# A change to a kernel

A Trainium2 kernel in raw Bass for eight cores. Each change is traced through the code before it is run; then its result is given, and at the end why.

## The inputs

The reference program's inputs, by name, type and shape, before any split over the cores:

~~~text
L0_attn_hidden_states: float32 [1, 2048, 128]
L0_attn_Wq: float32 [128, 128]
L0_attn_bq: float32 [128]
L0_attn_Wk: float32 [128, 128]
L0_attn_bk: float32 [128]
L0_attn_Wv: float32 [128, 128]
L0_attn_bv: float32 [128]
L0_attn_Wo: float32 [128, 128]
L0_attn_bo: float32 [128]
L0_attn_rel_W: float32 [3, 256]
L0_attn_rel_b: float32 [3]
L0_attn_logical_bias: float32 [16, 3]
L0_attn_gate_W: float32 [16, 128]
L0_attn_gate_b: float32 [16]
L0_ffn_Wr1: float32 [128, 64]
L0_ffn_br1: float32 [64]
L0_ffn_ln_scale: float32 [64]
L0_ffn_ln_bias: float32 [64]
L0_ffn_Wr2: float32 [64, 8]
L0_ffn_br2: float32 [8]
L0_ffn_W1: float32 [8, 128, 1024]
L0_ffn_b1: float32 [8, 1024]
L0_ffn_W2: float32 [8, 512, 128]
L0_ffn_b2: float32 [8, 128]
~~~

## The kernel

This version passes the check below. Parts that the changes do not touch are left out, as marked.

~~~python
from contextlib import ExitStack
from dataclasses import dataclass
import concourse.bass as bass
from concourse import mybir
F32 = mybir.dt.float32
F16 = mybir.dt.float16
I32 = mybir.dt.int32
ALU = mybir.AluOpType
ACT = mybir.ActivationFunctionType
AX_X = mybir.AxisListType.X
P = 128
NCORES = 8
S, D = 2048, 128
H, HD = 16, 8
# ... lines 15 to 17 left out
NS = 512
FC = S // NS
CT = NS // P
GROUPS, SIDES, GH = 4, 2, 2
SIDE = P // SIDES
PIECE = GH * HD
LOW_QUERIES, SHIFT_ROW, LOW_KEYS = PIECE, 2 * PIECE, 3 * PIECE
SHIFT_ROWS = 2 * GH
SHIFT_UNIT = 32.0
UQ = P // GH
UNITS = OWN // UQ
# ... lines 29 to 35 left out
HALVES = 2
# ... lines 37 to 39 left out
VG, VH = 4, 2
VP = H // VH
VW = VH * HD + 1
# ... lines 43 to 50 left out
FIRST = [("ident", P), ("wkC", D), ("bkC", 1), ("wqS", GROUPS * P),
         ("bqS", GROUPS), ("qmask", 1), ("zmask", GH), ("relI", 3), ("relJ", 3), ("gateT", 2 * H), ("relb", 3),
         ("gateb", H), ("gateb2", HPS), ("bias", 3 * BH)]
LATER = [("wvT", D), ("woT", GH * D), ("bv", VP * HD), ("bo", D), ("diag", IB), ("wr1", R1), ("br1", R1), ("lns", R1), ("lnb", R1),
         ("wr2", E), ("br2", E), ("b2", D), ("before", E * E), ("b1", E * 2 * FT)]
AT, n = {}, 0
for _name, _w in FIRST + LATER:
    AT[_name] = slice(n, n + _w)
# ... lines 59 to 62 left out
def build(nc, x, consts, w1, w2, out):
# ... lines 64 to 66 left out
    with ctx:
        def sb(name, shape, dt, c=ctx):
            return c.enter_context(nc.sbuf_tensor(name, shape, dt))
        def sem(name, c=ctx):
            return c.enter_context(nc.semaphore(name))
        psS = ctx.enter_context(nc.psum_tensor("psS", [P, 2, 2 * NS], F32))
        psO = ctx.enter_context(nc.psum_tensor("psO", [P, NS], F32))
        psM = ctx.enter_context(nc.psum_tensor("psM", [P, 2, NS], F32))
        psX = ctx.enter_context(nc.psum_tensor("psX", [P, NS], F32))
        banks = [psS[:, 0, 0:NS], psS[:, 0, NS:], psS[:, 1, 0:NS], psS[:, 1, NS:],
                 psO[:, :], psM[:, 0, :], psM[:, 1, :], psX[:, :]]
# ... lines 78 to 108 left out
def variance_and_bits(nc, dve, done, eps, g, t):
    variance_with_eps(nc, done, eps, g, slice(t, t + 1))
# ... lines 111 to 137 left out
def layer(nc, sb, sem, g):
    C, xs, banks, cst = g["C"], g["xs"], g["banks"], g["cst"]
    psS, psO, psM, psX = g["psS"], g["psO"], g["psM"], g["psX"]
    stats, mv, rstd, offset = g["stats"], g["mv"], g["rstd"], g["offset"]
    p_dram, a_dram, w1, w2, out = g["p_dram"], g["a_dram"], g["w1"], g["w2"], g["out"]
    with ExitStack() as ctx:
# ... lines 144 to 147 left out
        V = sb("V", [P, T, H // VH, VW], F32, ctx)
# ... lines 149 to 151 left out
        zm = sb("zm", [P, GH], F16, ctx)
        qum = sb("qum", [P, GROUPS, OWN], F16, ctx)
        qud = sb("qud", [P, GROUPS, OWN], F16, ctx)
        qb = sb("qb", [P, UNITS, GROUPS, GH, UQ], F16, ctx)
# ... lines 156 to 182 left out
        osb = sb("osb", [P, VH * P], F32, ctx)
        den = sb("den", [P, VH, VG], F32, ctx)
        att = sb("att", [P, VP, HD], F32, ctx)
        attT = sb("attT", [VP * HD, GH, P], F32, ctx)
# ... lines 187 to 209 left out
        names = ["first", "later", "bn", "rs", "xn", "xn_act", "tr", "xt", "kc", "kh", "kl", "units", "w_small", "w_q",
# ... lines 211 to 213 left out
                 "exps", "av", "osb", "o_ps", "den", "att", "attb", "aT_ps", "aT", "y_ps", "bo", "y", "st",
# ... lines 215 to 220 left out
        for half in range(HALVES):
            s[f"k_in{half}"] = sem(f"a_k_in{half}", ctx)
            for w in range(P // UQ):
                for v in range(SIDES):
                    s[f"st_in{half}{w}{v}"] = sem(f"a_st_in{half}{w}{v}", ctx)
                    if half:
                        s[f"st_late{half}{w}{v}"] = sem(f"a_st_late{half}{w}{v}", ctx)
        for w in range(P // UQ):
# ... lines 229 to 233 left out
        UB = UQ // IB // SIDES
        ST_INS = 16 * 2
        QSCALE = float(HD) ** -0.5
# ... lines 237 to 248 left out
        def cols(c):
            return slice(c * NS, (c + 1) * NS)
        def unit(n):
            return divmod(n, P // UQ)
        def relation_sums(t, c):
            half, at = divmod(c, FC // HALVES)
            return prob[:, t, half, :, at * NS:(at + 1) * NS]
# ... lines 256 to 259 left out
        WHOLE = slice(0, CW)
        QUARTERS = (slice(0, NS), slice(NS, CW))
        def place(t, c, cols=None):
            return 2 * (0 if (t, c) == (0, 0) else 3 + c if t == 1 else 1 + QUARTERS.index(cols))
        max_banks = (psM[:, 0, :], psM[:, 1, :], psX[:, :])
# ... lines 265 to 268 left out
        with nc.Block() as block:
            @block.sync
            def _(sp):
# ... lines 272 to 275 left out
                def stack_keys(half):
                    sp.wait_ge(s["kl"], 2 * (half + 1))
                    here = slice(half * CW, (half + 1) * CW)
                    for first, part in ((0, kh), (LOW_QUERIES, kh), (LOW_KEYS, kl)):
                        for v in range(SIDES):
                            sp.dma_start(kst[v * SIDE + first:v * SIDE + first + PIECE, :, here],
                                         part[v * SIDE:(v + 1) * SIDE, here]).then_inc(s[f"k_in{half}"], 16)
                def stack_probabilities(t, c, cols=WHOLE, landed="st_in"):
# ... lines 284 to 286 left out
                    if (t, c) == (0, 1):
                        for half in range(HALVES):
                            sp.wait_ge(s[f"k_in{half}"], K_INS)
# ... lines 290 to 294 left out
                    for w in range(P // UQ):
                        mine = slice(w * UQ, (w + 1) * UQ)
                        sp.dma_start(p_dram[k, mine, :, cols], pp[mine, k % 2, :, cols]).then_inc(s[f"p_out{w}"], 16)
                    for w in range(P // UQ):
                        mine = slice(w * UQ, (w + 1) * UQ)
# ... lines 300 to 311 left out
                    for v in range(SIDES):
                        sp.wait_ge(s[f"{landed}{c}{P // UQ - 1}{v}"], ST_INS * (t + 1))
# ... lines 314 to 327 left out
                def load_w1(e):
# ... lines 329 to 337 left out
                    for half in range(2):
                        if half:
                            sp.wait_ge(s[f"w1_in{e % 2}"], 16 * (2 * (e // 2) + 1))
                        here = slice(half * F, (half + 1) * F)
# ... lines 342 to 358 left out
            def _(pool):
# ... lines 360 to 365 left out
                nc.gpsimd.tensor_tensor(wnat[:, 0:2], C("relI")[:, 0:2], C("relI")[:, 2:3].to_broadcast([P, 2]),
                                        ALU.subtract).then_inc(s["w_nat"], 1)
                nc.gpsimd.tensor_copy(wnat[:, 2:], C("gateT")).then_inc(s["w_nat"], 1)
                nc.gpsimd.tensor_tensor(drb[:, :], C("relb")[:, 0:2], C("relb")[:, 2:3].to_broadcast([P, 2]),
                                        ALU.subtract).then_inc(s["w_nat"], 1)
                J = C("relJ")
                nc.gpsimd.tensor_tensor(dJ[:, 0:2], J[:, 0:2], J[:, 2:3].to_broadcast([P, 2]), ALU.subtract).then_inc(s["w_small"], 1)
                nc.gpsimd.tensor_tensor(dJ[:, 2:3], J[:, 1:2], J[:, 0:1], ALU.subtract).then_inc(s["w_small"], 1)
                L = C("bias").rearrange("p (r h) -> p r h", h=BH)
                nc.gpsimd.tensor_tensor(dL[:, 0:2, :], L[:, 0:2, :], L[:, 2:3, :].to_broadcast([P, 2, BH]),
# ... lines 376 to 386 left out
                nc.gpsimd.memset(V[:, :, :, VW - 1:VW], 1.0).then_inc(s["v_ones"], 1)
# ... lines 388 to 390 left out
                def diagonal(n):
                    t, w = unit(n)
                    blocks = slice(n * UB, (n + 1) * UB)
                    rows = slice(w * UB * H, (w + 1) * UB * H)
                    nc.gpsimd.tensor_tensor(
                        acur[:, t, rows, :],
                        ast[:, blocks, :].rearrange("p b (h a) -> p (b h) a", a=1).to_broadcast([P, UB * H, IB]),
                        diag[:, :].rearrange("p (a i) -> p a i", a=1).to_broadcast([P, UB * H, IB]),
# ... lines 399 to 412 left out
                def highs(t, c):
                    for w in range(P // UQ):
# ... lines 415 to 418 left out
                def queries(n):
                    full = [P, GROUPS, GH, UQ]
                    mine = qud[:, :, n * UQ:(n + 1) * UQ]
                    nc.gpsimd.tensor_tensor(qb[:, n], mine.rearrange("p g (a i) -> p g a i", a=1).to_broadcast(full),
                                            zm[:, :].rearrange("p (a z b) -> p a z b", a=1, b=1).to_broadcast(full),
# ... lines 424 to 428 left out
                for r in range(2):
                    nc.gpsimd.tensor_tensor(gated[:, :, r, :], gate, dL[:, r:r + 1, 0:H].to_broadcast([P, QT, H]),
                                            ALU.mult).then_inc(s["gate"], 1)
                nc.gpsimd.tensor_tensor(gtop[:, :, :], gate2, dL[:, 2:3, H:].to_broadcast([P, UNITS, HPS]),
                                        ALU.mult).then_inc(s["gate"], 1)
                pool.wait_ge(s["gate"], 3)
                for t in range(QT):
                    twice = gated[:, t, :, :].rearrange("p r (a h) -> p r a h", a=1).to_broadcast([P, 2, 2, H])
                    nc.gpsimd.tensor_copy(gparts[:, 0, t], twice).then_inc(s["gparts"], 1)
                for t in range(QT):
                    twice = gated[:, t, :, :].rearrange("p r (a h) -> p r a h", a=1).to_broadcast([P, 2, 2, H])
# ... lines 440 to 459 left out
                nc.gpsimd.tensor_tensor(xs[:, 0:QT, :], xs[:, 0:QT, :],
                                        C("bo").rearrange("p (a d) -> p a d", a=1).to_broadcast([P, QT, D]),
# ... lines 462 to 486 left out
            def _(act):
                act.dma_start(cst[:, 0:N_FIRST], g["consts"][:, 0:N_FIRST]).then_inc(s["first"], 16)
                act.preload_act_table_set("natural_log_exp_and_others")
                def root(c):
                    rough_root(nc, act, s["rs"], g, slice(CT * c, CT * (c + 1)), ROOT_STEPS * c)
                def normalize(c):
                    act.wait_ge(s["rs"], ROOT_STEPS * (c + 1))
                    for t in range(CT * c + ON_DVE, CT * (c + 1)):
                        nc.scalar.activation(xn[:, t, :], xs[:, t, :], ACT.Identity, bias=offset[:, t:t + 1],
                                             scale=rstd[:, t:t + 1]).then_inc(s["xn_act"], 1)
# ... lines 497 to 529 left out
                def probabilities(t, c, cols=WHOLE):
                    for step in (logarithm, probability, highs):
                        for r in range(2):
                            step(t, c, r, cols)
                def values(c):
                    act.wait_ge(s["v_ps"], c + 1)
                    nc.scalar.copy(V[:, CT * c:CT * (c + 1), :, 0:VW - 1],
                                   banks[VALUES[c % 2]].rearrange("p (t g n) -> p t g n", t=CT, g=H // VH)).then_inc(s["v"], 1)
                root(0)
                normalize(0)
                root(1)
                tokens(0)
                normalize(1)
# ... lines 543 to 545 left out
                normalize(2)
                root(3)
                normalize(3)
# ... lines 549 to 570 left out
                def top_columns(n):
# ... lines 572 to 574 left out
                    for z in range(GH):
                        half = slice(z * UQ, (z + 1) * UQ)
                        nc.scalar.activation(
                            shpad[half, :, :].rearrange("p g (v r) -> p g v r", v=SIDES)[:, :, :, SHIFT_ROW + GH + z],
                            gtop[half, n, :].rearrange("p (g v) -> p g v", v=SIDES), ACT.Copy,
                            scale=-1.0).then_inc(s["sh_top"], 1)
                def shift_rows(n):
# ... lines 582 to 584 left out
                    nc.scalar.activation(qb[row:row + SHIFT_ROWS, n].rearrange("p g z i -> p (g z i)"),
                                         psX[row:row + SHIFT_ROWS, :], ACT.Copy,
# ... lines 587 to 598 left out
                def copy_outputs(n):
# ... lines 600 to 602 left out
                    nc.scalar.copy(osb[:, :], psO[:, 0:VH * P]).then_inc(s["osb"], 1)
                def copy_transposed(n):
                    t, w = unit(n)
                    act.wait_ge(s["aT_ps"], n + 1)
                    if n >= 2 and w == 0:
                        act.wait_ge(s["y_ps"], t)
                    nc.scalar.copy(attT[:, :, w * UQ:(w + 1) * UQ],
                                   psX[0:VP * HD, 2 * P:3 * P].rearrange("p (z i) -> p z i", z=GH)).then_inc(s["aT"], 1)
                def copy_tokens(t):
                    act.wait_ge(s["xt2_ps"], t + 1)
                    nc.scalar.copy(xT2[:, t, :], banks[ROUTE[t]][:, 0:P]).then_inc(s["xt2"], 1)
                    act.wait_ge(s["xt2"], t + 1)
                    nc.scalar.copy(xp[:, 0, t, :], xT2[:, t, :]).then_inc(s["x_hi"], 1)
                def column_root(roots):
                    rough_root(nc, act, s[roots], g, slice(0, 1))
                def router_gelu(t):
                    if t == 0:
                        act.wait_ge(s["h0"], 9)
                        nc.scalar.activation(hu[:, :], hu[:, :], ACT.Exp, scale=-2.0 * GELU_SCALE).then_inc(s["gelu_exp"], 1)
                    else:
                        act.wait_ge(s["h1"], 6)
                        nc.scalar.activation(hg[:, 1, :], hr[:, 1, :], ACT.Gelu_apprx_tanh).then_inc(s["hg1"], 1)
                def copy_hidden(t):
                    act.wait_ge(s["hT_ps"], t + 1)
                    nc.scalar.copy(hT[:, t, :], banks[ROUTE[t]][0:R1, 2 * P:3 * P]).then_inc(s["hT"], 1)
                def sigmoid(t):
                    act.wait_ge(s[f"r{t}"], 10)
                    f, scale = ((ACT.Exp, -1.0), (ACT.Tanh, 0.5))[t]
                    nc.scalar.activation(apart[:, t, :], apart[:, t, :], f, scale=scale).then_inc(s["sig"], 1)
                def gelu(n):
                    t, e, ft, _ = hidden(n)
                    act.wait_ge(s["x2ps"], n + 1)
                    if n == 0:
                        act.wait_ge(s["b1_sc"], 2)
                    if n >= PACE:
                        act.wait_ge(s["hd"], n - PACE + 1)
                    nc.scalar.activation(G[:, n % PACE, :], banks[X2_BANKS[n % PACE]][:, 0:P], ACT.Gelu_apprx_tanh,
                                         bias=b1s[:, e, FT + ft:FT + ft + 1], scale=1.0 / WSCALE).then_inc(s["gl"], 1)
                shift_rows(0)
                top_columns(1)
                pieces = [(step, 1, c, r) for c in range(HALVES) for step in (logarithm, probability) for r in range(2)]
                beside = dict(zip((2, 4, 6, 8, 10, 12, 14, 17), pieces))
                beside.update({ROUTE_AT["copy_tokens"]: (copy_tokens, 0), ROUTE_AT["router_gelu"]: (router_gelu, 0),
                               ROUTE_AT["copy_hidden"]: (copy_hidden, 0), ROUTE_AT["sigmoid"]: (sigmoid, 0),
                               ROUTE_AT["token_statistics"] + 1: (column_root, "rs0"),
                               ROUTE_AT["router_statistics"] + 1: (column_root, "hrs0")})
                for k in range(STEPS):
                    n, j = divmod(k, T)
                    exps(k)
                    if n > 0 and j == 0:
# ... lines 653 to 665 stand in the diff
                          LAST_AT["router_gelu"]: router_gelu, LAST_AT["copy_hidden"]: copy_hidden,
                          LAST_AT["sigmoid"]: sigmoid}
                for n in range(HIDDEN):
                    gelu(n)
                    if n in beside:
                        beside[n](UNITS - 1 if n == LAST_AT["copy_transposed"] else QT - 1)
            @block.vector
            def _(dve):
                def statistics(c):
                    dve.wait_ge(s[f"x{c}"], 16)
                    tiles = range(CT * c, CT * (c + 1))
                    for t in tiles:
                        nc.vector.bn_stats(stats[:, t, :], xs[:, t, :]).then_inc(s["bn"], 1)
                    for i, t in enumerate(tiles):
                        dve.wait_ge(s["bn"], 2 * CT * c + i + 1)
                        nc.vector.bn_aggr(mv[:, t, :], stats[:, t, :]).then_inc(s["bn"], 1)
                    if c > 0:
                        dve.wait_ge(s["rs"], ROOT_STEPS * (c - 1) + 1)
                    dve.wait_ge(s["bn"], 2 * CT * (c + 1))
                    return slice(CT * c, CT * (c + 1))
                def normalize(c):
                    tiles = slice(CT * c, CT * (c + 1))
                    dve.wait_ge(s["rs"], ROOT_STEPS * c + 6)
                    nc.vector.scalar_tensor_tensor(offset[:, tiles], mv[:, tiles, 0], -1.0, rstd[:, tiles], ALU.mult,
                                                   ALU.mult).then_inc(s["rs"], 1)
                    for t in range(CT * c, CT * c + ON_DVE):
                        nc.vector.tensor_scalar(xn[:, t, :], xs[:, t, :], mv[:, t, 0:1], rstd[:, t:t + 1],
                                                ALU.subtract, ALU.mult).then_inc(s["xn"], 1)
                def root(c):
                    newton_root(nc, dve, s["rs"], g, slice(CT * c, CT * (c + 1)), ROOT_STEPS * c)
                def low_keys(c):
                    dve.wait_ge(s["kh"], c + 1)
                    nc.vector.scalar_tensor_tensor(kl[:, cols(c)], banks[KEYS[c]], C("bkC"), kh[:, cols(c)], ALU.add,
                                                   ALU.subtract).then_inc(s["kl"], 1)
                tiles = statistics(0)
                variance_with_eps(nc, s["rs"], LN_EPS, g, tiles)
                for c in range(FC):
                    if c + 1 < FC:
                        tiles = statistics(c + 1)
                    if c == 3:
                        low_keys(0)
                    root(c)
                    normalize(c)
                    if c + 1 < FC:
                        variance_with_eps(nc, s["rs"], LN_EPS, g, tiles)
                low_keys(1)
                dve.wait_ge(s["w_small"], 4)
                nc.vector.scalar_tensor_tensor(dL[:, 2, :], dL[:, 0, :], 0.0, dL[:, 1, :], ALU.max, ALU.max).then_inc(s["w_top"], 1)
# ... lines 714 to 716 left out
                nc.vector.tensor_tensor(alpha[:, :, :], nat[:, :, 0:2],
                                        drb[:, :].rearrange("p (a n) -> p a n", a=1).to_broadcast([P, QT, 2]),
                                        ALU.add).then_inc(s["nat"], 1)
                nc.vector.tensor_tensor(gate, nat[:, :, 2:],
                                        C("gateb").rearrange("p (a n) -> p a n", a=1).to_broadcast([P, QT, H]),
                                        ALU.add).then_inc(s["nat"], 1)
                nat2 = banks[NATURAL][:, P:P + UNITS * HPS].rearrange("p (n h) -> p n h", n=UNITS)
                nc.vector.tensor_tensor(gate2, nat2,
                                        C("gateb2").rearrange("p (a n) -> p a n", a=1).to_broadcast([P, UNITS, HPS]),
                                        ALU.add).then_inc(s["nat"], 1)
                dve.wait_ge(s["nat"], 1)
                nc.vector.tensor_scalar(turn[:, :, 0:2], alpha[:, :, :], -1.0, None, ALU.mult).then_inc(s["turn"], 1)
                nc.vector.tensor_tensor(turn[:, :, 2], alpha[:, :, 1], alpha[:, :, 0], ALU.subtract).then_inc(s["turn"], 1)
                nc.vector.tensor_tensor(turn[:, :, 3], alpha[:, :, 0], alpha[:, :, 1], ALU.subtract).then_inc(s["turn"], 1)
                for gr in range(GROUPS):
                    dve.wait_ge(s["qum"], gr // 2 * 2 + 2)
                    nc.vector.scalar_tensor_tensor(qud[:, gr, :], banks[OWN_QUERIES[gr // 2]][:, gr % 2 * OWN:(gr % 2 + 1) * OWN],
                                                   bqs[:, gr:gr + 1], qum[:, gr, :], ALU.add,
                                                   ALU.subtract).then_inc(s["qud"], 1)
                def sums(c):
                    dve.wait_ge(s["ex"], EXPS * c + 4)
                    a = relation_sums(0, c)
                    nc.vector.tensor_tensor(a, a, ex[:, 0, c % 2, :, :], ALU.add).then_inc(s["add0"], 1)
                    dve.wait_ge(s["add0"], c + 1)
                    nc.vector.tensor_scalar(a, a, CAP, None, ALU.min).then_inc(s["sum0"], 1)
                def cap(c):
                    dve.wait_ge(s["add_last"], c - FC // HALVES + 1)
                    a = relation_sums(0, c)
                    nc.vector.tensor_scalar(a, a, CAP, None, ALU.min).then_inc(s["sum0"], 1)
                def maxima(lo, hi):
                    for m in range(lo, min(hi, MAXS)):
                        dve.wait_ge(s["mxs"], m + 1)
                        nc.vector.reduce_max(mx[:, m:m + 1], psM[:, m % 2, :], AX_X).then_inc(s["mxused"], 1)
                def maximum(job):
                    if job.first:
                        dve.wait_ge(s["sh"], GH * job.unit)
                    dve.wait_ge(s["mxs"], job.done)
                    nc.vector.reduce_max(mx[:, job.m:job.m + 1], max_banks[job.bank], AX_X).then_inc(s["mxused"], 1)
                def shift(n):
                    dve.wait_ge(s["mxused"], MAXS * (n + 1))
                    dve.wait_ge(s["zero_sh"], 1)
                    if n > 0:
                        dve.wait_ge(s["sh_ps"], n)
                    for z in range(GH):
                        half = slice(z * UQ, (z + 1) * UQ)
                        nc.vector.tensor_reduce(
                            shpad[half, :, :].rearrange("p g (v r) -> p g v r", v=SIDES)[:, :, :, SHIFT_ROW + z],
                            mx[half, :].rearrange("p (c g v) -> p g v c", c=FC, v=SIDES), AX_X, ALU.max,
                            negate=True).then_inc(s["sh"], 1)
                def shift_rows(n):
                    dve.wait_ge(s["sh_ps"], n + 1)
                    dve.wait_ge(s["qb"], n + 1)
# ... lines 769 to 790 stand in the diff
                    nc.vector.tensor_tensor(xs[:, t, :], xs[:, t, :], psX[:, 3 * P:], ALU.add).then_inc(s["y"], 1)
                    dve.wait_ge(s["y"], t + 1)
                    nc.vector.bn_stats(stats[:, t, :], xs[:, t, :]).then_inc(s["st"], 1)
                def token_statistics(t):
                    dve.wait_ge(s["st"], t + 1)
                    nc.vector.bn_aggr(mv[:, t, :], stats[:, t, :]).then_inc(s[f"ag{t}"], 1)
                    dve.wait_ge(s[f"ag{t}"], 1)
                    if t == 0:
                        variance_with_eps(nc, s["rs0"], LN_EPS, g, slice(0, 1))
                    else:
                        variance_and_bits(nc, dve, s[f"rs{t}"], LN_EPS, g, t)
                def token_root(t):
                    guess_root(nc, dve, s[f"rs{t}"], g, t)
                def normalize_tokens(t):
                    dve.wait_ge(s[f"rs{t}"], ROOTED_STEPS[t])
                    nc.vector.tensor_scalar(xn2[:, t, :], xs[:, t, :], mv[:, t, 0:1], rstd[:, t:t + 1],
                                            ALU.subtract, ALU.mult).then_inc(s["xn2"], 1)
                def low_tokens(t):
                    dve.wait_ge(s["x_hi"], t + 1)
                    nc.vector.tensor_tensor(xp[:, 1, t, :], xT2[:, t, :], xp[:, 0, t, :], ALU.subtract).then_inc(s["x_lo"], 1)
                def router_statistics(t):
                    dve.wait_ge(s["h_ps"], t + 1)
                    done = s[f"h{t}"]
                    nc.vector.tensor_tensor(hr[:, t, :], banks[ROUTE[t]][:, P:P + R1], C("br1"), ALU.add).then_inc(done, 1)
                    dve.wait_ge(done, 1)
                    nc.vector.bn_stats(stats[:, t, :], hr[:, t, :]).then_inc(done, 1)
                    dve.wait_ge(done, 2)
                    dve.wait_ge(s["xn2"], t + 1)
                    nc.vector.bn_aggr(mv[:, t, :], stats[:, t, :]).then_inc(done, 1)
                def router_variance(t):
                    dve.wait_ge(s[f"h{t}"], 3)
                    if t == 0:
                        variance_with_eps(nc, s["hrs0"], ROUTER_EPS, g, slice(0, 1))
                    else:
                        variance_and_bits(nc, dve, s[f"hrs{t}"], ROUTER_EPS, g, t)
                def router_root(t):
                    guess_root(nc, dve, s[f"hrs{t}"], g, t)
                def normalize_router(t):
                    done, h = s[f"h{t}"], hr[:, t, :]
                    dve.wait_ge(s[f"hrs{t}"], ROOTED_STEPS[t])
                    nc.vector.tensor_scalar(h, h, mv[:, t, 0:1], rstd[:, t:t + 1], ALU.subtract, ALU.mult).then_inc(done, 1)
                    dve.wait_ge(done, 4)
                    nc.vector.tensor_tensor(h, h, C("lns"), ALU.mult).then_inc(done, 1)
                    dve.wait_ge(done, 5)
                    nc.vector.tensor_tensor(h, h, C("lnb"), ALU.add).then_inc(done, 1)
                def before_gelu():
                    done, h = s["h0"], hr[:, 0, :]
# ... lines 838 to 843 left out
                def after_gelu():
# ... lines 845 to 848 left out
                    nc.vector.reciprocal(hu[:, :], hu[:, :]).then_inc(done, 1)
                    dve.wait_ge(done, 11)
                    nc.vector.tensor_tensor(hg[:, 0, :], hr[:, 0, :], hu[:, :], ALU.mult).then_inc(s["hg0"], 1)
                def rank(t):
# ... lines 853 to 858 left out
                    mine = l.rearrange("p (e a) -> p e a", a=1).to_broadcast([P, E, E])
                    other = l.rearrange("p (a e) -> p a e", a=1).to_broadcast([P, E, E])
# ... lines 861 to 866 left out
                    nc.vector.tensor_tensor(flat(same), flat(same), C("before"), ALU.mult).then_inc(done, 1)
# ... lines 868 to 877 left out
                def compare(t):
# ... lines 879 to 882 left out
                    nc.vector.scalar_tensor_tensor(apart[:, t, :], l, 2.0, row[:, t:t + 1].to_broadcast([P, E]), ALU.mult,
                                                   ALU.subtract).then_inc(done, 1)
                def weigh(t):
                    done, a = s[f"r{t}"], apart[:, t, :]
                    dve.wait_ge(s["sig"], t + 1)
                    if t == 0:
                        nc.vector.tensor_scalar(a, a, 1.0, CAP, ALU.add, ALU.min).then_inc(done, 1)
                        dve.wait_ge(done, 11)
                        nc.vector.reciprocal(a, a).then_inc(done, 1)
# ... lines 892 to 898 left out
                    dve.wait_ge(s["wT_ps"], t + 1)
                    nc.vector.tensor_copy(wtT[:, t, :], banks[ROUTE[t]][0:E, 0:P]).then_inc(s["wT"], 1)
                def add_b2(t):
                    dve.wait_ge(s["b2_ps"], t + 1)
                    if t > 0:
                        dve.wait_ge(s["acc"], B2_BEFORE)
                    nc.vector.tensor_tensor(xs[:, t, :], xs[:, t, :], banks[ROUTE[t]][:, 2 * P:3 * P], ALU.add).then_inc(s["b2_in"], 1)
                def gated_hidden(n):
                    t, e, ft, to = hidden(n)
                    dve.wait_ge(s["x1ps"], n + 1)
                    dve.wait_ge(s["gl"], n + 1)
                    if ft == 0 and to >= 2:
                        dve.wait_ge(s["yps"], to - 1)
                    nc.vector.scalar_tensor_tensor(hid[:, to % 2, ft, :], banks[X1_BANKS[n % PACE]][:, 0:P],
                                                   b1s[:, e, ft:ft + 1], G[:, n % PACE, :], ALU.add,
                                                   ALU.mult).then_inc(s["hd"], 1)
                def gather(to):
                    t, e = divmod(to, E)
                    dve.wait_ge(s["yps"], to + 1)
                    if e == 0:
                        dve.wait_ge(s["wd"], t + 1)
                    if to in (0, B2_BEFORE):
                        dve.wait_ge(s["b2_in"], t + 1)
                    else:
                        dve.wait_ge(s["acc"], to)
                    nc.vector.scalar_tensor_tensor(xs[:, t, :], banks[SUM_BANK][:, 0:P], down_wts[:, t, e:e + 1], xs[:, t, :],
                                                   ALU.mult, ALU.add).then_inc(s["acc"], 1)
                sums(0)
                low_keys(2)
                low_keys(3)
                maxima(0, 2)
                sums(1)
                maxima(2, CAP_AT[0])
                cap(2)
                maxima(CAP_AT[0], CAP_AT[1])
                cap(3)
                maxima(CAP_AT[1], MAXS)
                shift(0)
                shift_rows(0)
                dve.wait_ge(s["v"], FC)
                nc.vector.memset(psO[:, :], 0.0).then_inc(s["zero_o"], 1)
                for k in range(STEPS):
                    n, j = divmod(k, T)
                    if n + 1 < UNITS and j == SHIFT_AT:
                        shift(n + 1)
                    for job in MAXIMA_AT[k]:
                        maximum(job)
# ... lines 946 to 952 stand in the diff
                        token_statistics(0)
                    if k == ROUTE_AT["token_root"]:
                        improve_column(nc, dve, s["rs0"], g, 0)
                    if k == ROUTE_AT["normalize_tokens"]:
                        normalize_tokens(0)
                    if k == ROUTE_AT["low_tokens"]:
                        low_tokens(0)
                    if k == ROUTE_AT["router_statistics"]:
                        router_statistics(0)
                        router_variance(0)
                    if k == ROUTE_AT["normalize_router"]:
                        improve_column(nc, dve, s["hrs0"], g, 0)
                        normalize_router(0)
                        before_gelu()
                    if k == ROUTE_AT["after_gelu"]:
                        after_gelu()
                    if k == ROUTE_AT["rank"]:
                        rank(0)
                        count(0)
                        choose(0)
                        compare(0)
                    if k == ROUTE_AT["weigh"]:
                        weigh(0)
                copy_weights(0)
                add_b2(0)
                last = QT - 1
                beside = {LAST_AT["residual"]: residual, LAST_AT["token_statistics"]: token_statistics,
                          LAST_AT["token_root"]: token_root, LAST_AT["normalize_tokens"]: normalize_tokens,
                          LAST_AT["low_tokens"]: low_tokens, LAST_AT["router_statistics"]: router_statistics,
                          LAST_AT["router_variance"]: router_variance, LAST_AT["router_root"]: router_root,
                          LAST_AT["normalize_router"]: normalize_router, LAST_AT["rank"]: rank, LAST_AT["count"]: count,
                          LAST_AT["choose"]: choose, LAST_AT["compare"]: compare, LAST_AT["weigh"]: weigh,
                          LAST_AT["copy_weights"]: copy_weights, LAST_AT["add_b2"]: add_b2}
                for n in range(HIDDEN):
                    t, e, ft, to = hidden(n)
                    gated_hidden(n)
                    if n == LAST_AT["normalize"]:
                        normalize(UNITS - 1)
                    if n in beside:
                        beside[n](last)
                    if ft == FT - 2 and to > 0:
                        gather(to - 1)
                gather(QT * E - 1)
            @block.tensor
            def _(pe):
                pe.wait_ge(s["first"], 16)
                def tokens(c):
# ... lines 1000 to 1012 left out
                def natural():
# ... lines 1014 to 1017 left out
                    for n in range(UNITS):
                        for z in range(GH):
                            ins = nc.tensor.matmul(banks[NATURAL][z * UQ:(z + 1) * UQ, P + n * HPS:P + (n + 1) * HPS],
                                                   xT[:, n * UQ:(n + 1) * UQ],
# ... lines 1022 to 1047 left out
                def max_product(n, m, out):
                    c, gr, v = max_of(m)
                    side = slice(v * SIDE, (v + 1) * SIDE)
# ... lines 1051 to 1067 left out
                def shift_transpose(n):
# ... lines 1069 to 1071 left out
                    pe.wait_ge(s["sh"], GH * (n + 1))
                    pe.wait_ge(s["sh_top"], GH * (n + 1))
                    for gr in range(GROUPS):
                        ins = nc.tensor.transpose(psX[:, gr * P:(gr + 1) * P], shpad[:, gr, :], C("ident"))
# ... lines 1076 to 1078 left out
                def bias(k, block, v, own):
# ... lines 1080 to 1083 left out
                    side, b, at = slice(rows * SIDE, rows * SIDE + ROWS), w * UB + block, (SIDES * block + rows) * IB
# ... lines 1085 to 1116 left out
                def product(k, gr, v):
                    n, j = divmod(k, T)
                    side = slice(v * SIDE, (v + 1) * SIDE)
# ... lines 1120 to 1149 left out
                def times_v(k):
# ... lines 1151 to 1154 left out
                    for a in range(VP // VG):
                        for r in range(VG):
                            at = a * VG + r
                            ins = nc.tensor.matmul(psO[32 * r:32 * r + VW, a * P:(a + 1) * P], V[:, j, at, :],
# ... lines 1159 to 1161 left out
                def outputs(n):
# ... lines 1163 to 1165 left out
                    for a in range(VP // VG):
                        ins = nc.tensor.transpose(psX[:, a * P:(a + 1) * P], osb[:, a * P:(a + 1) * P], C("ident"))
                    ins.then_inc(s["o_ps"], 1)
                def out_transpose(n):
                    pe.wait_ge(s["attb"], n + 1)
                    nc.tensor.transpose(psX[0:VP * HD, 2 * P:3 * P], att[:, :, :].rearrange("p h d -> p (h d)"),
                                        C("ident")).then_inc(s["aT_ps"], 1)
                def out_project(t):
                    pe.wait_ge(s["aT"], 2 * (t + 1))
                    wo = C("woT").rearrange("p (z d) -> p z d", z=GH)
                    for z in range(GH):
                        ins = nc.tensor.matmul(psX[:, 3 * P:], attT[:, z, :], wo[0:VP * HD, z, :], start=z == 0, stop=z == GH - 1)
# ... lines 1178 to 1200 left out
                def up(n):
# ... lines 1202 to 1210 left out
                    for half, done, used, bank in ((1, "x2ps", "gl", X2_BANKS[n % PACE]), (0, "x1ps", "hd", X1_BANKS[n % PACE])):
                        if n >= PACE:
                            pe.wait_ge(s[used], n - PACE + 1)
                        here = slice(half * F + ft * P, half * F + (ft + 1) * P)
# ... lines 1215 to 1282 left out
                beside = {ROUTE_AT["transpose_tokens"]: transpose_tokens, ROUTE_AT["router_hidden"]: router_hidden,
                          ROUTE_AT["transpose_hidden"]: transpose_hidden, ROUTE_AT["router_logits"]: router_logits}
                for k in range(STEPS):
# ... lines 1286 to 1293 left out
                            own_biases(k)
                        products(k)
                        if k == 0:
                            other_biases(0)
                        for job in jobs[:SIDES]:
                            maximum(job)
                        jobs = jobs[SIDES:]
                    if k == 2:
                        pe.wait_ge(s["zero_o"], 1)
                    if k > 1:
                        times_v(k - 2)
                    for job in jobs:
                        maximum(job)
                    if n > 0 and j == OUTPUTS_AT:
                        outputs(n - 1)
                    if n > 0 and j == OUT_TRANSPOSE_AT:
                        out_transpose(n - 1)
                    if n > 0 and n % 2 == 0 and j == PROJECT_AT:
                        out_project(n // 2 - 1)
                    if n + 1 < UNITS and j == SHIFT_AT:
                        shift_transpose(n + 1)
                    if k in beside:
                        beside[k](0)
                other_biases(STEPS - 1)
                times_v(STEPS - 2)
                up(0)
                times_v(STEPS - 1)
                transpose_weights(0)
                up(1)
                weighted_b2(0)
                outputs(UNITS - 1)
                beside = {LAST_AT["out_transpose"]: out_transpose, LAST_AT["out_project"]: out_project,
                          LAST_AT["transpose_tokens"]: transpose_tokens, LAST_AT["router_hidden"]: router_hidden,
                          LAST_AT["transpose_hidden"]: transpose_hidden, LAST_AT["router_logits"]: router_logits,
                          LAST_AT["transpose_weights"]: transpose_weights, LAST_AT["weighted_b2"]: weighted_b2}
                for n in range(2, HIDDEN):
                    t, e, ft, to = hidden(n)
                    up(n)
                    if to > 0:
                        for part in DOWN_AT[ft]:
                            down(to - 1, part)
                    if n in beside:
                        beside[n](UNITS - 1 if n == LAST_AT["out_transpose"] else QT - 1)
                for part in range(FT):
                    down(QT * E - 1, part)
def x_view(x):
    return x.rearrange("(t p) d -> p t d", p=P)
# ... lines 1341 to 1347 stand in the diff
@dataclass
class Maximum:
    unit: int
    m: int
    bank: int
    first: bool
    free: int
    done: int
def maxima_jobs():
    at, done, used = [[] for _ in range(STEPS)], MAXS, [MAXS - 1, MAXS, 0]
    for n in range(1, UNITS):
        begin = 0 if n == 1 else T * (n - 2) + SHIFT_AT
        lone = LONE_AT if n == 1 else ()
        pairs = PAIRS - len(lone) // SIDES
        for p in range(pairs):
            k = begin + p
            places = [(SIDES * p + v, v) for v in (1, 0)]
            if k in lone:
                places.append((SIDES * pairs + lone.index(k), THIRD))
            for m, bank in places:
                done += 1
                at[k].append(Maximum(n, m, bank, not at[k] and p == 0, used[bank], done))
                used[bank] = done
    return at
MAXIMA_AT = maxima_jobs()
ROUTE_AT = {"token_statistics": 39, "token_root": 41, "normalize_tokens": 46, "transpose_tokens": 49, "copy_tokens": 49,
            "low_tokens": 50, "router_hidden": 51, "router_statistics": 51, "normalize_router": 53, "router_gelu": 57,
            "after_gelu": 57, "transpose_hidden": 60, "copy_hidden": 60, "router_logits": 61, "rank": 61, "sigmoid": 63,
            "weigh": 63}
LAST_AT = {"normalize": 1, "out_transpose": 4, "copy_transposed": 4, "out_project": 5, "residual": 5, "token_statistics": 6,
           "token_root": 7, "normalize_tokens": 13, "transpose_tokens": 15, "copy_tokens": 15, "low_tokens": 16,
           "router_hidden": 17, "router_statistics": 17, "router_variance": 18, "router_root": 19, "normalize_router": 25,
           "router_gelu": 27, "transpose_hidden": 29, "copy_hidden": 29, "router_logits": 31, "rank": 31, "count": 32,
           "choose": 33, "compare": 34, "sigmoid": 36, "weigh": 37, "transpose_weights": 40, "copy_weights": 40,
           "weighted_b2": 43, "add_b2": 43}
CAP_AT = (18, 26)
WARM = (1, 3, 4, 0)
B2_BEFORE = (LAST_AT["add_b2"] - 2) // FT
DOWN_AT = ((), (0, 1), (2, 3), ())
_NAMES = ["attn_Wq", "attn_bq", "attn_Wk", "attn_bk", "attn_Wv", "attn_bv", "attn_Wo", "attn_bo", "attn_rel_W",
          "attn_rel_b", "attn_logical_bias", "attn_gate_W", "attn_gate_b", "ffn_Wr1", "ffn_br1", "ffn_ln_scale",
          "ffn_ln_bias", "ffn_Wr2", "ffn_br2", "ffn_b1", "ffn_b2"]
def kernel(**inputs):
    import numpy as np
    import concourse.bacc as bacc
    from concourse.bass_utils import run_bass_kernel_spmd
    g = {n: np.asarray(inputs["L0_" + n]) for n in _NAMES}
    packed = np.zeros((P, N_CONST), np.float32)
    def put(name, a):
        packed[:, AT[name]] = a
    put("wvT", g["attn_Wv"].T)
    def by_tile(a):
        return a.reshape(SIDES, GROUPS, GH, HD, -1)
    put("wkC", by_tile(g["attn_Wk"]).transpose(0, 2, 3, 1, 4).reshape(D, D).T)
    put("bkC", by_tile(g["attn_bk"]).transpose(0, 2, 3, 1, 4).reshape(D, 1))
    wo = g["attn_Wo"].T.reshape(VP, GH, HD, D).transpose(0, 2, 1, 3)
    packed[:VP * HD, AT["woT"]] = wo.reshape(VP * HD, GH * D)
    def by_side(a):
        return a.reshape(SIDES, GROUPS, GH, -1).transpose(2, 1, 0, 3)
    gate_w = by_side(g["attn_gate_W"]).reshape(H, D)
    put("gateT", np.concatenate([g["attn_gate_W"], gate_w]).T)
    put("relI", g["attn_rel_W"][:, :D].T)
    put("relJ", g["attn_rel_W"][:, D:].T)
    wq = by_tile(g["attn_Wq"]).reshape(SIDES, GROUPS, PIECE, D).transpose(1, 0, 2, 3)
    bq = by_tile(g["attn_bq"]).reshape(SIDES, GROUPS, PIECE, 1).transpose(1, 0, 2, 3)
    wq_rows = np.zeros((GROUPS, SIDES, 4, PIECE, D), np.float32)
    bq_rows = np.zeros((GROUPS, SIDES, 4, PIECE, 1), np.float32)
    for piece in (0, 1, 3):
        wq_rows[:, :, piece] = wq
        bq_rows[:, :, piece] = bq
    put("wqS", wq_rows.reshape(GROUPS * P, D).T)
    put("bqS", bq_rows.reshape(GROUPS, P).T)
    low = np.zeros((SIDES, 4, PIECE), np.float32)
    low[:, 1] = 1
    put("qmask", low.reshape(P, 1))
    put("zmask", np.tile(np.repeat(np.eye(GH, dtype=np.float32), HD, axis=0), (P // PIECE, 1)))
    put("gateb2", np.repeat(by_side(g["attn_gate_b"]).reshape(GH, HPS), UQ, axis=0))
    bias = g["attn_logical_bias"]
    sides = np.repeat(by_side(bias).reshape(GH, HPS, 3).transpose(0, 2, 1), UQ, axis=0)
    put("bias", np.concatenate([np.broadcast_to(bias.T, (P, 3, H)), sides], 2).reshape(P, -1))
    bv = g["attn_bv"].reshape(VP, GH, HD).transpose(1, 0, 2)
    put("bv", np.repeat(bv.reshape(GH, VP * HD), UQ, axis=0))
# ... lines 1430 to 1453 left out
~~~

## The check

Each version is built for the chip and then run in the instruction-level simulator with its race detector on. The run must end, and the outputs must be finite and agree with the reference within bounds. A version can fail by a data race, a semaphore race, a deadlock, NaN or inf, wrong values, a read of memory that it has not written, or a refusal by the build. The simulator fills memory that was never written with NaN and refuses most reads of bytes that still belong to an earlier tile.

## Change 1, to the kernel above

~~~diff
--- before.py
+++ after.py
@@ -653,13 +653,13 @@
                         copy_outputs(n - 1)
                     if n > 0 and j == OUT_TRANSPOSE_AT - 1:
                         copy_transposed(n - 1)
-                    if k in beside:
-                        step, *which = beside[k]
-                        step(*which)
                     if j == SHIFT_AT and n + 1 < UNITS:
                         shift_rows(n + 1)
                         if n + 2 < UNITS:
                             top_columns(n + 2)
+                    if k in beside:
+                        step, *which = beside[k]
+                        step(*which)
                 act.preload_act_table_set("gelu_apprx_tanh_and_others")
                 copy_outputs(UNITS - 1)
                 beside = {LAST_AT["copy_transposed"]: copy_transposed, LAST_AT["copy_tokens"]: copy_tokens,
@@ -769,22 +769,29 @@
                     nc.vector.tensor_scalar(qb[SHIFT_ROW:SHIFT_ROW + SHIFT_ROWS, n].rearrange("p g z i -> p (g z i)"),
                                             psX[SHIFT_ROW:SHIFT_ROW + SHIFT_ROWS, :], 1.0 / SHIFT_UNIT, None,
                                             ALU.mult).then_inc(s["shrow"], 1)
-                def normalize(n):
+                def output_sums(n):
                     dve.wait_ge(s["o_ps"], n + 1)
                     if n > 0:
                         dve.wait_ge(s["aT_ps"], n)
+                    sums_of = psX[:, 0:VH * P].rearrange("p (a r w) -> p a r w", a=VP // VG, r=VG)[:, :, :, VW - 1]
+                    nc.vector.reciprocal(den[:, :, :], sums_of).then_inc(s["den"], 1)
+                def divide(n, z):
+                    dve.wait_ge(s["den"], n + 1)
                     v = psX[:, 0:VH * P].rearrange("p (a r w) -> p a r w", a=VP // VG, r=VG)
-                    nc.vector.reciprocal(den[:, :, :], v[:, :, :, VW - 1]).then_inc(s["den"], 1)
-                    dve.wait_ge(s["den"], n + 1)
-                    for z in range(GH):
-                        half = slice(z * UQ, (z + 1) * UQ)
-                        nc.vector.tensor_tensor(att[half, :, :].rearrange("p (a r) d -> p a r d", a=VP // VG),
-                                                v[half, :, :, z * HD:(z + 1) * HD],
-                                                den[half, :, :].rearrange("p a (r b) -> p a r b", b=1)
-                                                .to_broadcast([UQ, VP // VG, VG, HD]), ALU.mult).then_inc(s["att"], 1)
+                    half = slice(z * UQ, (z + 1) * UQ)
+                    nc.vector.tensor_tensor(att[half, :, :].rearrange("p (a r) d -> p a r d", a=VP // VG),
+                                            v[half, :, :, z * HD:(z + 1) * HD],
+                                            den[half, :, :].rearrange("p a (r b) -> p a r b", b=1)
+                                            .to_broadcast([UQ, VP // VG, VG, HD]), ALU.mult).then_inc(s["att"], 1)
+                def add_bv(n):
                     dve.wait_ge(s["att"], GH * (n + 1))
                     a = att[:, :, :].rearrange("p h d -> p (h d)")
                     nc.vector.tensor_tensor(a, a, C("bv"), ALU.add).then_inc(s["attb"], 1)
+                def normalize(n):
+                    output_sums(n)
+                    for z in range(GH):
+                        divide(n, z)
+                    add_bv(n)
                 def residual(t):
                     dve.wait_ge(s["y_ps"], t + 1)
                     dve.wait_ge(s["bo"], 1)
@@ -946,7 +953,11 @@
                     if n + 1 < UNITS and j == SHIFT_AT:
                         shift_rows(n + 1)
                     if n > 0 and j == OUTPUTS_AT:
-                        normalize(n - 1)
+                        output_sums(n - 1)
+                    if n > 0 and OUTPUTS_AT < j <= OUTPUTS_AT + GH:
+                        divide(n - 1, j - OUTPUTS_AT - 1)
+                    if n > 0 and j == OUTPUTS_AT + GH + 1:
+                        add_bv(n - 1)
                     if n > 0 and n % 2 == 0 and j == PROJECT_AT:
                         residual(n // 2 - 1)
                     if k == ROUTE_AT["token_statistics"]:
@@ -1341,7 +1352,7 @@
 def max_of(m):
     c, rest = divmod(m, SIDES * GROUPS)
     return c, rest // SIDES, rest % SIDES
-OUTPUTS_AT, OUT_TRANSPOSE_AT, PROJECT_AT = 2, 4, 6
+OUTPUTS_AT, OUT_TRANSPOSE_AT, PROJECT_AT = 2, 6, 8
 SHIFT_AT = 14
 LONE_AT = (3, 6, 9, 12)
 THIRD = 2
~~~

### Trace

1. The diff, hunk by hunk.
 - ACT loop: the `beside[k]` call moves below `shift_rows(n + 1)` and `top_columns(n + 2)`. It touches `qb`, `shpad`, psX and the logarithm/probability pieces.
 - DVE helpers: `normalize` splits into `output_sums`, `divide` and `add_bv`. Buffers are psX, `den`, `att`; semaphores are `o_ps`, `aT_ps`, `den`, `att`, `attb`.
 - DVE loop: the parts run at j = 2, then 3 and 4 (GH = 2), then 5.
 - Constants: `OUT_TRANSPOSE_AT` goes 4 to 6 and `PROJECT_AT` goes 6 to 8. `OUTPUTS_AT`, `SHIFT_AT`, `LONE_AT`, `ROUTE_AT` and `LAST_AT` keep their values.

2. Loop numbers. `FC` = 2048/512 = 4 and `CT` = 4. `V` has T tiles, filled by `V[:, CT * c:CT * (c + 1)]` for each chunk (`dve.wait_ge(s["v"], FC)`), so T = 16. The definitions of T and OWN are left out. With the queries split over eight cores, OWN = 256, UNITS = 256/64 = 4, STEPS = 64 and QT = 2. Each engine takes `n, j = divmod(k, T)`.

3. ACT reorder: which k has both a `beside` entry and j = 14? SHIFT_AT hits k = 14, 30, 46. The `beside` keys are 2, 4, 6, 8, 10, 12, 14, 17 and the routing keys 40, 49, 52, 57, 60, 63. Only k = 14 coincides. Piece 6 there is `(probability, 1, 1, 0)`. Can `shift_rows(1)` wait on that piece? It needs the transpose of unit 1's shifts, which waits `sh` and `sh_top`. `top_columns(1)` was issued before the loop, and DVE supplies `sh` from maxima. Piece 7 comes only at k = 17, so nothing needing the complete t = 1 chunk could be required by k = 14. The bodies of `logarithm` and `probability` are left out; no printed line closes a cycle here.

4. Split normalize, first trip, n = 1. At k = 18, `output_sums(0)` waits `o_ps` ≥ 1 and writes `den` from psX columns `VW - 1` of each group, incrementing `den` to 1. At k = 19, `divide(0, 0)` waits `den` ≥ 1, reads psX and `den` on partitions 0 to 63 and writes `att[0:64]`. At k = 20, `divide(0, 1)` does the same for 64 to 127. At k = 21, `add_bv(0)` waits `att` ≥ 2 and raises `attb` to 1. The counts match the old ones: one `den`, two `att` and one `attb` per unit. The operands are unchanged: one PSUM tensor and one SBUF tensor into SBUF, legal for VectorE.

5. Does some PE write reach psX between k = 18 and k = 21? The bank stays in use by DVE for longer, and the Trainium skill's page on PSUM makes any overlap of two engines in one bank and quadrant an error. Besides the `outputs(0)` at k = 18 that `output_sums(0)` waits for through `o_ps`, candidates are `maximum` on bank THIRD, `out_transpose`, `out_project` and `shift_transpose`. The THIRD jobs exist only for n == 1 jobs, at k = 3, 6, 9, 12. `out_transpose(0)` now sits at k = 22 behind `pe.wait_ge(s["attb"], n + 1)`, so it follows both divides by semaphore. `out_project` waits `aT`, later still. `shift_transpose` is at j = 14. The value of ROUTE is left out, so its bank at k = 49 to 63 cannot be placed. No overlap shows in the printed lines.

6. Is `den` or `att` overwritten early? `output_sums(1)` at k = 34 waits `aT_ps` ≥ 1. That increment follows `attb` ≥ 1, which follows `att` ≥ 2, so both readers of the old `den` have completed. `out_transpose` has also read `att` by then. Those lines close it for every later unit as well.

7. ACT side of the moved transpose. `copy_transposed(0)` is now at j = 5, k = 21, after `exps(21)`. It waits `aT_ps` ≥ 1, which PE gives at k = 22 after its `product` calls of that step and `times_v(20)`. Those need exponentials already issued by ACT up to k = 21 if psS alternates two buffers as its shape suggests. DVE reaches `add_bv(0)` at its own k = 21. The distance of one step between ACT and PE is the same as with 3 and 4, and it resolves.

8. Project and residual, moved from j = 6 to j = 8. The condition is `n > 0 and n % 2 == 0 and j == PROJECT_AT`, which holds in the loop only for n = 2. The old k was 32 + 6 = 38; the new k is 32 + 8 = 40. What on DVE needs residual(0)? `ROUTE_AT["token_statistics"]` is 39 and was not changed.

9. Run DVE at k = 39 (n = 2, j = 7). `residual` is skipped, since 7 is not 8. `if k == ROUTE_AT["token_statistics"]:` holds and calls `token_statistics(0)`. Its first line is `dve.wait_ge(s["st"], t + 1)`, that is `st` ≥ 1. Who increments `st`? The one printed producer is the `bn_stats` at the end of `residual(t)`: `.then_inc(s["st"], 1)`. `residual(0)` is placed on this same DVE queue at k = 40, behind the wait. At this point `st` is 0. The statistics of the early `statistics(c)` increment `bn`, not `st`, so they do not help.

10. Could another engine's work release it? PE supplies `y_ps`, which `residual` waits on, and ACT the `aT` before it; neither printed stream raises `st`. The DVE queue is strict and in order, and the wait holds it, so k = 40 is never issued. The old value 38 put `residual(0)` one step ahead of 39, which is why the pair worked.

11. Effects downstream. ACT reaches `column_root` on `rs0` at k = 40, a chain fed by `variance_with_eps` in the blocked call. The DVE maxima for unit 3 (k = 30 to 45) also stop partway, so `mxused` stalls PE as well. Everything drains into waits. `LAST_AT` is not derived from the moved constants: there `residual` at 5 still precedes `token_statistics` at 6.

12. Weighing. Steps 3 to 7 leave the split itself ordered, with only left-out lines unseen. The fault of steps 8 to 10 is certain on every schedule, because producer and waiter share one in-order queue in the wrong order. No earlier race or bad value was found before k = 39. The forecast is a hang: DVE waits for `st` ≥ 1 in `token_statistics(0)`, while the only increment stands one step behind it.

Verdict before the run: it deadlocks (chance of passing: 2 in 100).

### Result

The version deadlocked.

~~~text
DeadlockException: Deadlock detected!
simulate(): machine quiescent with 58 timeline(s) still parked — deadlock:
  core 0 I-1519: parked on SemWait { wait: SyncWait { sync_type: semaphore, id: 167, ant_name: Some("a_st"), wait_mode: sem_ge_imm, wait_value: Some(1), wait_reg: None }, receive_overhead_ns: 7 }
  core 0 I-236: parked on SemWait { wait: SyncWait { sync_type: semaphore, id: 196, ant_name: Some("a_acc"), wait_mode: sem_ge_imm, wait_value: Some(8), wait_reg: None }, receive_overhead_ns: 0 }
  core 0 I-3820: parked on SemWait { wait: SyncWait { sync_type: semaphore, id: 146, ant_name: Some("a_mxused"), wait_mode: sem_ge_imm, wait_value: Some(117), wait_reg: None }, receive_overhead_ns: 29 }
[cut]
~~~

## Trying a fix

Steps 8 to 10 found this: the cut message shows I-1519 parked on `a_st` at 1, as `token_statistics(0)` at k = 39 precedes `residual(0)` at k = 40. The repair moves the statistics to 40, where the loop calls `residual` first, and so keeps the new `PROJECT_AT`.

~~~diff
--- before.py
+++ after.py
@@ -1382,5 +1382,5 @@
     return at
 MAXIMA_AT = maxima_jobs()
-ROUTE_AT = {"token_statistics": 39, "token_root": 41, "normalize_tokens": 46, "transpose_tokens": 49, "copy_tokens": 49,
+ROUTE_AT = {"token_statistics": 40, "token_root": 41, "normalize_tokens": 46, "transpose_tokens": 49, "copy_tokens": 49,
             "low_tokens": 50, "router_hidden": 51, "router_statistics": 51, "normalize_router": 53, "router_gelu": 57,
             "after_gelu": 57, "transpose_hidden": 60, "copy_hidden": 60, "router_logits": 61, "rank": 61, "sigmoid": 63,
~~~

At k = 40 VectorE now raises `st` in `residual(0)` before waiting for it. ScalarE's `column_root` moves to k = 41 by its `+ 1`, a free key, and `improve_column` at 41 waits only for that root, which needs VectorE work of step 40. No count changes. The remaining risk is a second fault among left-out waits on psX or `attT`, hidden until now because the run stopped here; the printed order makes it unlikely. Chance of passing: 88 in 100.

The patched version passed the check.

The run confirms that `st` is now raised ahead of its wait; the patched version was not run on a chip. The patch cures the fault and keeps all of the change. It gives up the distance of one step from ScalarE's `column_root` (k = 40 before) to `improve_column` (k = 41): both now stand at k = 41, and moving `"token_root"` to 42 would restore it. The forecast's "waits only for that root" guessed at the left-out body of `improve_column`.

## Why change 1 failed

The deciding rule comes from the order of the code, together with the strict FIFO that the Trainium skill's page on PSUM gives for VectorE: a wait cannot be met by an increment that stands later on its own queue. Before the change 38 < 39 protected the pair, and nothing else tied the two tables. A chip would hang too.

The trace in hindsight. The forecast of the trace was right, and steps 8 to 10 decided it. Recounted and holding: the ACT coincidence at k = 14 with `(probability, 1, 1, 0)` in step 3, the trips k = 18 to 21 in step 4, the `THIRD` jobs at 3, 6, 9, 12 in step 5, and unit 3's maxima at k = 30 to 45 in step 11.

Step 11's claim that `mxused` stalls PE fits the parked value 117: 96 maxima come before unit 3, and k = 30 to 39 adds 20, so the count stops at 116. That the parked wait is PE's is likely, since its line is left out.

Steps 3 and 7 rested on left-out bodies (`logarithm`, `probability`, the start of PE's loop), and step 5 left the bank in `ROUTE` open. The pass of the patched version settles those doubts for the check, since it keeps the split and the ACT reorder.

To carry over. When a schedule constant such as `PROJECT_AT` moves a producer within an unrolled in-order stream, convert both it and every consumer placed by a separate table such as `ROUTE_AT` to the same step number k, and check that the increment is still issued before the wait on that queue.
